# A change to a kernel

A Trainium2 kernel in raw Bass. Each change is traced through the code before it is run; then its result is given, and at the end why.

## The inputs

From the reference program:

~~~python
kernel_name = 'mk_adj_resnorm_d1_adj_r2_861b0e'
_drawn_inputs = setup_inputs
def setup_inputs(seed: int=0):
    np.random.seed(seed)
    _w = jnp.asarray
    def _rec_inputs():
        import jax
        import jax.numpy as jnp
        _gk = jax.random.key(seed)
        x = 7.22e-05 + 1 * jax.random.normal(jax.random.fold_in(_gk, 1), (64, 128, 256), jnp.float32)
        _a = jax.random.bernoulli(jax.random.fold_in(_gk, 2), 0.0625, (64, 128, 128))
        _a = jnp.logical_or(_a, jnp.swapaxes(_a, -1, -2))
        _a = jnp.logical_or(_a, jnp.eye(128, dtype=bool))
        _af = _a.astype(jnp.float32)
        _af = _af * jax.random.uniform(jax.random.fold_in(_gk, 3), (64, 128, 128), jnp.float32, 0.05, 1)
        adj = _af
        return (x, adj)
    x, adj = _rec_inputs()
    def _L0_gnn_setup():
        import jax, jax.numpy as jnp
        import numpy as np
        EPS_LN = 1e-05
        def hypergraph_conv(x, adj, W, b):
            N, C, _ = adj.shape
            H = (adj != 0).astype(x.dtype)
            w = adj.reshape(N, -1)[:, :C]
            xw = jnp.einsum('ncd,hd->nch', x, W)
            Dn = jnp.einsum('nce,ne->nc', H, w)
            Dn = jnp.where(Dn > 0, 1.0 / Dn, 0.0)
            Be = H.sum(axis=1)
            Be = jnp.where(Be > 0, 1.0 / Be, 0.0)
            m = Be[:, :, None] * jnp.einsum('nce,nch->neh', H, xw)
            out = Dn[:, :, None] * jnp.einsum('nce,neh->nch', H, m)
            return out + b
        def layer_norm(x, g, b):
            mu = jnp.mean(x, axis=-1, keepdims=True)
            var = jnp.var(x, axis=-1, keepdims=True)
            return (x - mu) * jax.lax.rsqrt(var + EPS_LN) * g + b
        key = jax.random.key(seed)
        ks = jax.random.split(key, 4)
        N, C, Din, Dh, Dout = (16, 512, 256, 512, 256)
        x = jax.random.normal(ks[0], (N, C, Din), dtype=jnp.float32)
        adj = jax.random.uniform(ks[1], (N, C, C), dtype=jnp.float32, minval=0.1, maxval=1.0)
        W1 = jax.random.normal(ks[2], (Dh, Din), dtype=jnp.float32) * (1.0 / np.sqrt(Din))
        b1 = jnp.zeros((Dh,), dtype=jnp.float32)
        gamma = jnp.ones((Dh,), dtype=jnp.float32)
        beta = jnp.zeros((Dh,), dtype=jnp.float32)
        W2 = jax.random.normal(ks[3], (Dout, Dh), dtype=jnp.float32) * (1.0 / np.sqrt(Dh))
        b2 = jnp.zeros((Dout,), dtype=jnp.float32)
        return {'x': x, 'adj': adj, 'W1': W1, 'b1': b1, 'gamma': gamma, 'beta': beta, 'W2': W2, 'b2': b2}
    _L0_gnn_all = _L0_gnn_setup()
    _L0_gnn_in = {k: v for k, v in _L0_gnn_all.items() if k in ('W1', 'b1', 'gamma', 'beta', 'W2', 'b2')}
    del _L0_gnn_all
    return {'x': x, 'adj': adj, 'L0_gnn_W1': _L0_gnn_in['W1'], 'L0_gnn_b1': _L0_gnn_in['b1'], 'L0_gnn_gamma': _L0_gnn_in['gamma'], 'L0_gnn_beta': _L0_gnn_in['beta'], 'L0_gnn_W2': _L0_gnn_in['W2'], 'L0_gnn_b2': _L0_gnn_in['b2']}
def setup_inputs(seed=0):
    import zlib
    import numpy as np
    out = dict(_drawn_inputs(seed))
    spreads = {'L0_gnn_b1': (0.0, 0.1),
     'L0_gnn_gamma': (1.0, 0.2),
     'L0_gnn_beta': (0.0, 0.1),
     'L0_gnn_b2': (0.0, 0.342)}
    factors = {}
    for name, (base, spread) in spreads.items():
        noise = np.random.default_rng([zlib.crc32(name.encode()), seed]).standard_normal(out[name].shape)
        drawn = base * np.exp(spread * noise) if base else spread * noise
        out[name] = jnp.asarray(drawn.astype(out[name].dtype))
    for name, factor in factors.items():
        out[name] = (out[name] * factor).astype(out[name].dtype)
    return out
~~~

## The kernel

This version passes the check below. Parts that the changes do not touch are left out, as marked.

~~~python
from contextlib import ExitStack
import concourse.bass as bass
from concourse import mybir
ALU = mybir.AluOpType
ACT = mybir.ActivationFunctionType
AX = mybir.AxisListType
F32 = mybir.dt.float32
F32R = mybir.dt.float32r
BF16 = mybir.dt.bfloat16
P = 128
PER = 4
BANK = 512
EPS = 1e-5
WARM_UP = 30
TINY = 1.1754944e-38
def hypergraph_block(nc, x, adj, W1, b1, gamma, beta, W2, b2, out):
    N, C, DIN = x.shape
    HID = W1.shape[0]
    DOUT = W2.shape[0]
    KD, KH = DIN // P, HID // P
    GROUPS = N // PER
    assert C == P and DIN == DOUT == 2 * P and HID == BANK and GROUPS % 2 == 0
# ... lines 23 to 26 left out
    with ExitStack() as ctx:
        def sb(name, shape, dt=F32):
            return ctx.enter_context(nc.sbuf_tensor(name, shape, dt))
        def sem(name):
            return ctx.enter_context(nc.semaphore(name))
        ident = sb("ident", [P, P])
        ident_b = sb("ident_b", [P, P], BF16)
        ones = sb("ones", [P, P])
# ... lines 35 to 52 left out
        h_sb = sb("h_sb", [P, PER, P], BF16)
        hw_sb = sb("hw_sb", [P, PER, P])
        degree = sb("degree", [P, 4, PER])
        hd_sb = sb("hd_sb", [P, PER, P])
        ht_sb = sb("ht_sb", [P, PER, P])
        members = sb("members", [P, PER])
        binv = sb("binv", [P, 2, PER])
        htdb_sb = sb("htdb_sb", [P, PER, P])
        at_sb = sb("at_sb", [P, PER, P])
        at_hi = sb("at_hi", [P, 2, PER, P], F32R)
        at_lo = sb("at_lo", [P, 2, PER, P], F32R)
# ... lines 64 to 70 left out
        q_sb = sb("q_sb", [P, PER * P])
        q_scratch = sb("q_scratch", [P, PER, P])
# ... lines 73 to 83 left out
        rstd2 = sb("rstd2", [P, PER])
        shift2 = sb("shift2", [P, PER])
        bank_h = ctx.enter_context(nc.psum_tensor("bank_h", [P, BANK], F32))
        bank_hd = ctx.enter_context(nc.psum_tensor("bank_hd", [P, BANK], F32))
        bank_v = ctx.enter_context(nc.psum_tensor("bank_v", [P, 2, BANK], F32))
        bank_g = ctx.enter_context(nc.psum_tensor("bank_g", [P, PER, BANK], F32))
        bank_h_bf = bank_h[:, :].bitcast(BF16)
        SUM = DOUT
# ... lines 92 to 96 left out
        consts_ready = sem("consts_ready")
# ... lines 98 to 101 left out
        w2_ready, beta_ready, c2_made = sem("w2_ready"), sem("beta_ready"), sem("c2_made")
        c2_ready = sem("c2_ready")
        degree_step, d_ready = sem("degree_step"), sem("d_ready")
        hd_ready, h_turned, hd_turned = sem("hd_ready"), sem("h_turned"), sem("hd_turned")
        ht_ready, b_step, b_ready, htdb_ready = sem("ht_ready"), sem("b_step"), sem("b_ready"), sem("htdb_ready")
        h_ready, at_made, at_ready = sem("h_ready"), sem("at_made"), sem("at_ready")
        at_hi_ready, at_lo_ready = sem("at_hi_ready"), sem("at_lo_ready")
        g_hi_ready, g_lo_ready = sem("g_hi_ready"), sem("g_lo_ready")
        u_made, u_hi_ready, u_lo_ready = sem("u_made"), sem("u_hi_ready"), sem("u_lo_ready")
        v_made, relu_ready, sq_ready = sem("v_made"), sem("relu_ready"), sem("sq_ready")
        r_hi_ready, r_lo_ready = sem("r_hi_ready"), sem("r_lo_ready")
        sq0_ready, pairs_ready = sem("sq0_ready"), sem("pairs_ready")
        q_ready, q_turned, q_summed = sem("q_ready"), sem("q_turned"), sem("q_summed")
        g_made, stat1_step, var1_ready, rstd1_ready = sem("g_made"), sem("stat1_step"), sem("var1_ready"), sem("rstd1_ready")
        g_ready, y_made = sem("g_ready"), sem("y_made")
        xb_ready, z_ready = sem("xb_ready"), sem("z_ready")
# ... lines 118 to 122 left out
        def graph(n):
            return slice(n * P, (n + 1) * P)
        def graphs(half):
            return slice(0, PER) if half is None else slice(half * (PER // 2), (half + 1) * (PER // 2))
        def each(half):
            return range(PER)[graphs(half)]
        def arrival(i, odd, times):
            return (i - odd) * (8 * times) + 16 * times
        def pipeline(eng, step):
            for i in range(3):
                step(i, i % 2, first=(i == 0))
            with eng.Fori(0, GROUPS // 2 - 3) as t:
                step(t * 2 + 3, 1)
                step(t * 2 + 4, 0)
            for i in range(GROUPS - 3, GROUPS):
                step(i, i % 2, ahead=min(GROUPS - 1 - i, 2))
        block = ctx.enter_context(nc.Block())
        @block.sync
        def _(sp):
            def load_adj(i, odd):
                sp.dma_start(adj_sb[:, odd], adj_dram[:, bass.ds(i * PER, PER)]).then_inc(adj_in[odd], 16)
                row = adj[bass.ds(i * PER, PER), 0, :].unsqueeze(0).to_broadcast([P, PER, P])
                sp.dma_start(w_sb[:, odd], row).then_inc(adj_in[odd], 16)
            def load_x(i, odd):
                sp.dma_start(x_sb[:, odd], x_dram[:, bass.ds(i * PER, PER)]).then_inc(x_in[odd], 16)
            def load_ahead(i, odd):
                sp.wait_ge(d_ready, i + 1)
                load_adj(i + 2, odd)
                sp.wait_ge(u_made, (i + 1) * KD)
                sp.wait_ge(xb_ready, i + 1)
                load_x(i + 2, odd)
            def store(i, odd, half=None):
                part, n = graphs(half), len(each(half))
                sp.wait_ge(out_ready, i + (half or 0) + 1)
                sp.dma_start(out_dram[:, bass.ds(i * PER + part.start, n)],
                             z_sb[:, odd, part]).then_inc(stored[odd], 16)
            load_adj(0, 0)
            sp.dma_start(w1_raw[:, :, :], W1.rearrange("(k p) d -> p k d", p=P)).then_inc(weights_in[1], 16)
            sp.dma_start(w2_raw[:, :, :], W2.rearrange("(k p) h -> p k h", p=P)).then_inc(weights_in[2], 16)
            load_x(0, 0)
            load_adj(1, 1)
            sp.dma_start(b2_half[:, :], b2.unsqueeze(0).to_broadcast([P, DOUT])).then_inc(weights_in[3], 16)
            load_x(1, 1)
            load_ahead(0, 0)
            load_ahead(1, 1)
            with sp.Fori(0, GROUPS // 2 - 2) as t:
                load_ahead(t * 2 + 2, 0)
                store(t * 2, 0)
                load_ahead(t * 2 + 3, 1)
                store(t * 2 + 1, 1)
            for i in range(GROUPS - 4, GROUPS - 1):
                store(i, i % 2)
            for half in range(2):
                store(GROUPS - 1, 1, half)
            sp.wait_ge(stored[0], 8 * GROUPS)
            sp.wait_ge(stored[1], 8 * GROUPS + 16)
        @block.tensor
        def _(pe):
            def turn_h(j, first=False):
                pe.wait_ge(h_ready, j + 1)
                if not first:
                    pe.wait_ge(at_hi_ready, j)
                    if not isinstance(j, int) or j >= 2:
                        pe.wait_ge(q_summed, j - 1)
                for n in range(PER):
                    mm = pe.transpose(bank_h_bf[:, graph(n)], h_sb[:, n], ident_b[:, :])
                mm.then_inc(h_turned, 1)
            def turn_hd(j):
                pe.wait_ge(hd_ready, j + 1)
                pe.wait_ge(htdb_ready, j * 2)
                for n in range(PER):
                    mm = pe.transpose(bank_hd[:, graph(n)], hd_sb[:, n], ident[:, :])
                mm.then_inc(hd_turned, 1)
            def make_at(j):
                pe.wait_ge(ht_ready, j + 1)
                pe.wait_ge(htdb_ready, j * 2 + 2)
                for n in range(PER):
                    mm = pe.matmul(bank_h[:, graph(n)], ht_sb[:, n], htdb_sb[:, n], start=True, stop=True)
                mm.then_inc(at_made, 1)
            def make_u(j, odd, bank_free):
                pe.wait_ge(at_ready, j + 1)
                pe.wait_ge(x_in[odd], arrival(j, odd, 1))
                for c in range(KD):
                    bank_free(c)
                    for n in range(PER):
                        mm = pe.matmul(bank_v[:, c, graph(n)], x_sb[:, odd, n, graph(c)], at_sb[:, n],
                                       start=True, stop=True)
                    mm.then_inc(u_made, 1)
# ... lines 211 to 224 left out
            def start_g(i, n, chunks):
                for k in chunks:
                    pe.matmul(bank_g[:, n, 0:W2COLS], r_hi[:, k, graph(n)], w2_hi[:, k], start=(k == 0), stop=False)
                    pe.matmul(bank_g[:, n, 0:DOUT], r_hi[:, k, graph(n)], w2_lo[:, k], start=False, stop=False,
                              skip_group_check=True)
            def make_g(i, n, last=False):
                if n == 0:
                    pe.wait_ge(r_hi_ready, (i + 1) * KH)
                start_g(i, n, range(KH // 2 if n == 0 else 0, KH))
                if n == 0:
                    pe.wait_ge(r_lo_ready, (i + 1) * KH)
                for k in range(KH):
                    mm = pe.matmul(bank_g[:, n, 0:W2COLS], r_lo[:, k, graph(n)], w2_hi[:, k], start=False,
                                   stop=(k == KH - 1))
                if n == PER - 1 or (last and n == PER // 2 - 1):
                    mm.then_inc(g_made, 1)
            def turn_q(i, ahead):
                if ahead:
                    pe.wait_ge(at_hi_ready, i + 2)
                pe.wait_ge(q_ready, i + 1)
                for n in range(PER):
                    mm = pe.transpose(bank_h[:, graph(n)], q_sb[:, graph(n)], ident[:, :])
                mm.then_inc(q_turned, 1)
            def make_y(i, odd, half, bank_free):
                pe.wait_ge(at_lo_ready, i + 1)
                pe.wait_ge(g_lo_ready, i * 2 + (half + 1))
                bank_free()
                for n in each(half):
                    for m, (a, g) in enumerate(((at_hi, g_hi), (at_hi, g_lo), (at_lo, g_hi))):
                        mm = pe.matmul(bank_v[:, half, (n % 2) * DOUT:(n % 2 + 1) * DOUT], a[:, odd, n], g[:, n],
                                       start=(m == 0), stop=(m == 2))
                mm.then_inc(y_made, 1)
            pe.wait_ge(consts_ready, 2)
            for _ in range(WARM_UP):
                pe.transpose(bank_hd[:, :].bitcast(BF16)[:, graph(0)], ident_b[:, :], ident_b[:, :])
            turn_h(0, first=True)
            pe.wait_ge(weights_in[1], 16)
            for c in range(KD):
                for k in range(KH):
                    mm = pe.transpose(bank_g[:, c, graph(k)], w1_raw[:, k, graph(c)], ident[:, :])
            mm.then_inc(w1_turned, 1)
            pe.wait_ge(weights_in[0], 48)
            pe.transpose(bank_v[:, 0, 0:3 * KH], vec_rows[:, :], ident[0:3 * KH, 0:3 * KH]).then_inc(vec_turned, 1)
            turn_hd(0)
            pe.wait_ge(weights_in[2], 16)
            for k in range(KH):
                for c in range(KD):
                    mm = pe.transpose(bank_g[:, 2 + k // 2, (k % 2) * DOUT + c * P:(k % 2) * DOUT + (c + 1) * P],
                                      w2_raw[:, c, graph(k)], ident[:, :])
            mm.then_inc(w2_turned, 1)
            make_at(0)
            make_u(0, 0, lambda c: pe.wait_ge(vec_ready, 1))
            def sum_w2():
                pe.wait_ge(w2_scaled, 1)
                pe.wait_ge(consts_ready, 3)
                for k in range(KH):
                    mm = pe.matmul(bank_g[:, 0, 0:DOUT], ones[:, :], w2_g[:, k], start=(k == 0), stop=(k == KH - 1))
                mm.then_inc(w2_summed, 1)
            def make_c2():
                pe.wait_ge(beta_ready, 1)
                pe.wait_ge(w2_t_ready, 1)
                for k in range(KH):
                    mm = pe.matmul(bank_g[:, 1, 0:DOUT], beta_b[:, k], w2_t[:, k], start=(k == 0), stop=(k == KH - 1))
                mm.then_inc(c2_made, 1)
            def step(i, odd, first=False, ahead=2):
                for k in range(KH):
                    if first and k == 0:
                        pe.wait_ge(w1_ready, 1)
                    make_v(i, k)
                    if first and k == 1:
                        sum_w2()
                    if ahead and k == 1:
                        turn_h(i + 1)
                        turn_hd(i + 1)
                if first:
                    make_c2()
                else:
                    make_y(i - 1, 1 - odd, 0, lambda: pe.wait_ge(relu_ready, i * KH + 3))
                    pe.wait_ge(r_hi_ready, i * KH + 2)
                    start_g(i, 0, range(KH // 2))
                    make_y(i - 1, 1 - odd, 1, lambda: pe.wait_ge(relu_ready, i * KH + 4))
                if ahead:
                    make_at(i + 1)
                if first:
                    pe.wait_ge(r_hi_ready, KH // 2)
                    pe.wait_ge(w2_ready, 1)
                    start_g(i, 0, range(KH // 2))
                make_g(i, 0)
                if ahead:
                    if first:
                        make_u(i + 1, 1 - odd, lambda c: pe.wait_ge(relu_ready, KH - 1 + c))
                    else:
                        make_u(i + 1, 1 - odd, lambda c: pe.wait_ge(z_ready, i * 2 - 1 + c))
                if first:
                    pe.wait_ge(c2_ready, 1)
                make_g(i, 1, last=not ahead)
                turn_q(i, ahead)
                make_g(i, 2)
                make_g(i, 3)
            pipeline(pe, step)
            for half in range(2):
                pe.wait_ge(g_ready, (GROUPS - 1) * 2 + half + 1)
                for n in each(half):
                    mm = pe.matmul(bank_v[:, half, (n % 2) * DOUT:(n % 2 + 1) * DOUT], at_sb[:, n], g_sb[:, n],
                                   start=True, stop=True)
                mm.then_inc(y_made, 1)
        @block.scalar
        def _(act):
            def make_hd(j):
                act.wait_ge(d_ready, j + 1)
                act.wait_ge(hd_turned, j)
                for n in range(PER):
                    ins = nc.scalar.activation(hd_sb[:, n], h_sb[:, n], ACT.Copy, scale=degree[:, 3, n:n + 1])
                ins.then_inc(hd_ready, 1)
            def read_ht(j):
                act.wait_ge(h_turned, j + 1)
                act.wait_ge(at_made, j)
                act.wait_ge(b_ready, j)
                for n in range(PER):
                    ins = nc.scalar.activation(ht_sb[:, n], bank_h_bf[:, graph(n)], ACT.Copy,
                                               accum_out=members[:, n:n + 1])
                ins.then_inc(ht_ready, 1)
            def read_htdb(j, half):
                if half == 0:
                    act.wait_ge(hd_turned, j + 1)
                    act.wait_ge(b_ready, j + 1)
                for n in each(half):
                    ins = nc.scalar.activation(htdb_sb[:, n], bank_hd[:, graph(n)], ACT.Copy,
                                               scale=binv[:, 1, n:n + 1])
                ins.then_inc(htdb_ready, 1)
            def read_at(j, odd):
                act.wait_ge(at_made, j + 1)
                act.wait_ge(at_lo_ready, j)
                nc.scalar.activation(at_sb[:, :, :].rearrange("p n c -> p (n c)"), bank_h[:, :],
                                     ACT.Copy).then_inc(at_ready, 1)
            def read_at_hi(j, odd):
                nc.scalar.activation(at_hi[:, odd].rearrange("p n c -> p (n c)"), bank_h[:, :],
                                     ACT.Copy).then_inc(at_hi_ready, 1)
            def split_u(j):
                for c in range(KD):
                    act.wait_ge(u_made, j * KD + (c + 1))
                    nc.scalar.activation(u_hi[:, c], bank_v[:, c], ACT.Copy).then_inc(u_hi_ready, 1)
            def relu(i, k, first):
                act.wait_ge(v_made, i * KH + (k + 1))
                if not first:
                    act.wait_ge(r_lo_ready, i * KH + (k + 1 - KH))
                    if k == 0:
                        act.wait_ge(pairs_ready, i * 2 - 1)
                nc.scalar.activation(r_sb[:, k], bank_v[:, k % 2], ACT.Relu,
                                     bias=vec[:, k:k + 1]).then_inc(relu_ready, 1)
            def square(i, k, first):
                act.wait_ge(relu_ready, i * KH + (k + 1))
                if not first:
                    act.wait_ge(pairs_ready, i * 2 + (k // 2 - 1))
                nc.scalar.activation(sq_sb[:, k], r_sb[:, k], ACT.Square).then_inc(sq_ready if k else sq0_ready, 1)
            def normalise(i, odd):
                act.wait_ge(shift2_ready, i + 1)
                for n in range(PER):
                    ins = nc.scalar.activation(z_sb[:, odd, n], z_sb[:, odd, n], ACT.Identity,
                                               bias=shift2[:, n:n + 1], scale=rstd2[:, n:n + 1])
                ins.then_inc(out_ready, 1)
            def sum_q(i):
                act.wait_ge(q_turned, i + 1)
                if not isinstance(i, int) or i >= 1:
                    act.wait_ge(var1_ready, i)
                for n in range(PER):
                    ins = nc.scalar.activation(q_scratch[:, n], bank_h[:, graph(n)], ACT.Copy,
                                               accum_out=sum_sq[:, n:n + 1])
                ins.then_inc(q_summed, 1)
            for n, v in enumerate((b1, gamma, beta)):
                act.dma_start(vec_rows[n * KH:(n + 1) * KH, :],
                              v.rearrange("(k p) -> k p", p=P)).then_inc(weights_in[0], 16)
            read_ht(0)
            act.wait_ge(vec_turned, 1)
            nc.scalar.activation(vec[:, :], bank_v[:, 0, 0:3 * KH], ACT.Copy).then_inc(vec_ready, 1)
            read_htdb(0, 0)
            read_htdb(0, 1)
            act.wait_ge(w1_turned, 1)
            nc.scalar.activation(w1_hi[:, :, :], bank_g[:, 0:KD], ACT.Copy).then_inc(w1_hi_ready, 1)
            read_at(0, 0)
            read_at_hi(0, 0)
            split_u(0)
            make_hd(1)
            act.wait_ge(vec_ready, 1)
            def step(i, odd, first=False, ahead=2):
                relu(i, 0, first)
                if not ahead:
                    square(i, 0, first)
                relu(i, 1, first)
                if first:
                    act.wait_ge(w2_scaled, 1)
                    nc.scalar.activation(w2_t[:, :, :].rearrange("p k o -> p (k o)"),
                                         bank_g[:, 2:4].rearrange("p b o -> p (b o)"), ACT.Copy).then_inc(w2_t_ready, 1)
                if ahead:
                    read_ht(i + 1)
                else:
                    square(i, 1, first)
                if first:
                    act.wait_ge(w2_centred, 1)
                    nc.scalar.activation(w2_hi[:, :, 0:DOUT], w2_g[:, :, :], ACT.Copy).then_inc(w2_hi_ready, 1)
                relu(i, 2, first)
                if ahead:
                    read_htdb(i + 1, 0)
                else:
                    square(i, 2, first)
                relu(i, 3, first)
                if ahead:
                    read_htdb(i + 1, 1)
                    square(i, 1, first)
                    square(i, 2, first)
                    read_at(i + 1, 1 - odd)
                square(i, 3, first)
                if ahead:
                    read_at_hi(i + 1, 1 - odd)
                    split_u(i + 1)
                if not isinstance(i, int) or i >= 2:
                    normalise(i - 2, odd)
                sum_q(i)
                if ahead == 2:
                    make_hd(i + 2)
            pipeline(act, step)
            normalise(GROUPS - 2, 0)
        @block.vector
        def _(dve):
            def make_h(j, odd):
                dve.wait_ge(adj_in[odd], arrival(j, odd, 2))
                dve.wait_ge(h_turned, j)
                nc.vector.tensor_scalar(h_sb[:, :, :], adj_sb[:, odd], 0.0, None,
                                        ALU.not_equal).then_inc(h_ready, 1)
# ... lines 454 to 458 left out
            def guard_d(j):
                dve.wait_ge(degree_step, j * 3 + 1)
                nc.vector.tensor_scalar(degree[:, 1], degree[:, 0], TINY, None, ALU.max).then_inc(degree_step, 1)
            def invert_d(j):
                dve.wait_ge(degree_step, j * 3 + 2)
                nc.vector.reciprocal(degree[:, 2], degree[:, 1]).then_inc(degree_step, 1)
            def select_d(j):
                dve.wait_ge(degree_step, j * 3 + 3)
                dve.wait_ge(hd_ready, j)
                nc.vector.scalar_tensor_tensor(out=degree[:, 3], in0=degree[:, 0], scalar=0.0, in1=degree[:, 2],
                                               op0=ALU.is_gt, op1=ALU.mult).then_inc(d_ready, 1)
            def make_d(j, odd):
                make_h(j, odd)
                guard_d(j)
                invert_d(j)
                select_d(j)
            def make_b(j):
                dve.wait_ge(ht_ready, j + 1)
                nc.vector.tensor_scalar(binv[:, 0], members[:, :], 1.0, None, ALU.max).then_inc(b_step, 1)
                dve.wait_ge(b_step, j + 1)
                dve.wait_ge(htdb_ready, j * 2)
                nc.vector.reciprocal(binv[:, 1], binv[:, 0]).then_inc(b_ready, 1)
            def split_u(j, chunks=range(KD)):
                for c in chunks:
                    dve.wait_ge(u_hi_ready, j * KD + (c + 1))
                    nc.vector.tensor_tensor(u_lo[:, c], bank_v[:, c], u_hi[:, c].bitcast(F32),
                                            ALU.subtract).then_inc(u_lo_ready, 1)
            def make_var1(i, half=None):
                part, done = graphs(half), i + (half or 0)
                dve.wait_ge(g_made, done + 1)
                nc.vector.tensor_scalar(stat1[:, 0, part], bank_g[:, part, SUM], 1.0 / HID, None,
                                        ALU.mult).then_inc(stat1_step, 1)
                dve.wait_ge(stat1_step, done * 3 + 1)
                nc.vector.tensor_tensor(stat1[:, 1, part], stat1[:, 0, part], stat1[:, 0, part],
                                        ALU.mult).then_inc(stat1_step, 1)
                dve.wait_ge(q_summed, i + 1)
                dve.wait_ge(stat1_step, done * 3 + 2)
                nc.vector.scalar_tensor_tensor(out=stat1[:, 2, part], in0=sum_sq[:, part], scalar=1.0 / HID,
                                               in1=stat1[:, 1, part], op0=ALU.mult,
                                               op1=ALU.subtract).then_inc(stat1_step, 1)
                dve.wait_ge(stat1_step, done * 3 + 3)
                nc.vector.tensor_scalar(stat1[:, 3, part], stat1[:, 2, part], 0.0, EPS, ALU.max,
                                        ALU.add).then_inc(var1_ready, 1)
# ... lines 502 to 518 left out
            def split_r(i, k):
                dve.wait_ge(r_hi_ready, i * KH + (k + 1))
                nc.vector.tensor_tensor(r_lo[:, k], r_sb[:, k], r_hi[:, k].bitcast(F32),
                                        ALU.subtract).then_inc(r_lo_ready, 1)
# ... lines 523 to 548 left out
            def make_var2(i, half=None):
                part, done = graphs(half), i + (half or 0)
                dve.wait_ge(out_ready, i)
                dve.wait_ge(stats_ready, i * 2 + (2 if half is None else half + 1))
                if half is None:
                    dve.sem_inc(vector_passed, 1)
                for n in each(half):
                    ins = nc.vector.bn_aggr(mv_sb[:, n], bn_sb[:, n])
                ins.then_inc(mean2_ready, 1)
                dve.wait_ge(mean2_ready, done + 1)
                nc.vector.tensor_scalar(mean2[:, part], mv_sb[:, part, 0], -1.0, None, ALU.mult)
                nc.vector.tensor_scalar(var2[:, part], mv_sb[:, part, 1], EPS, None, ALU.add).then_inc(var2_ready, 1)
            make_d(0, 0)
            dve.wait_ge(d_ready, 1)
            for n in range(PER):
                ins = nc.vector.tensor_scalar(hd_sb[:, n], h_sb[:, n], degree[:, 3, n:n + 1], None, ALU.mult)
            ins.then_inc(hd_ready, 1)
            make_b(0)
            dve.wait_ge(w1_hi_ready, 1)
            nc.vector.tensor_tensor(w1_lo[:, :, :], bank_g[:, 0:KD], w1_hi[:, :, :].bitcast(F32),
                                    ALU.subtract).then_inc(w1_ready, 1)
            make_d(1, 1)
            split_u(0)
            dve.wait_ge(w2_turned, 1)
            dve.wait_ge(vec_ready, 1)
            for k in range(KH):
                ins = nc.vector.tensor_scalar(w2_g[:, k], bank_g[:, 2 + k // 2, (k % 2) * DOUT:(k % 2 + 1) * DOUT],
                                              vec[:, KH + k:KH + k + 1], None, ALU.mult)
            ins.then_inc(w2_scaled, 1)
            def centre_w2():
                dve.wait_ge(w2_summed, 1)
# ... lines 580 to 583 left out
            def split_w2():
                dve.wait_ge(w2_hi_ready, 1)
                nc.vector.tensor_tensor(w2_lo[:, :, :], w2_g[:, :, :], w2_hi[:, :, 0:DOUT].bitcast(F32),
                                        ALU.subtract).then_inc(w2_ready, 1)
            def read_c2():
                dve.wait_ge(c2_made, 1)
                nc.vector.tensor_copy(c2[:, :], bank_g[:, 1, 0:DOUT]).then_inc(c2_ready, 1)
            def step(i, odd, first=False, ahead=2):
                if first:
                    centre_w2()
                else:
                    make_var1(i - 1)
                    if not isinstance(i, int) or i >= 2:
                        make_var2(i - 2)
                    read_g(i - 1)
                split_r(i, 0)
                if ahead:
                    make_b(i + 1)
                if not first:
                    split_g(i - 1)
                split_r(i, 1)
                if first:
                    split_w2()
                split_r(i, 2)
                if not ahead:
                    sum_pair(i, 0)
                    split_r(i, 3)
# ... lines 611 to 633 left out
                if ahead == 2:
                    invert_d(i + 2)
                    select_d(i + 2)
            pipeline(dve, step)
            make_var1(GROUPS - 1, 0)
            make_var2(GROUPS - 2)
            make_var1(GROUPS - 1, 1)
# ... lines 641 to 687 left out
            def split_r(i, k):
                pool.wait_ge(relu_ready, i * KH + (k + 1))
                pool.sem_inc(pool_passed, 1)
                nc.gpsimd.tensor_scalar(r_hi[:, k], r_sb[:, k], 1.0, 1.0, ALU.mult, ALU.mult).then_inc(r_hi_ready, 1)
# ... lines 692 to 711 left out
            def square(i, first):
                if not first:
                    pool.wait_ge(pairs_ready, i * 2 - 1)
                pool.wait_ge(relu_ready, i * KH + 1)
                nc.gpsimd.tensor_tensor(sq_sb[:, 0], r_sb[:, 0], r_sb[:, 0], ALU.mult).then_inc(sq0_ready, 1)
            def step(i, odd, first=False, ahead=2):
                if not first:
                    inverse_std1(i - 1)
                split_r(i, 0)
                if not first:
                    split_g(i - 1)
                split_r(i, 1)
                split_r(i, 2)
                split_r(i, 3)
                if ahead:
                    square(i, first)
                if not isinstance(i, int) or i >= 2:
                    inverse_std2(i - 2)
                add_b2(i, odd, None if first else i * 2 - 2)
                if ahead:
                    split_at(i + 1, 1 - odd)
# ... lines 733 to 739 left out
_INS = ["x", "adj", "L0_gnn_W1", "L0_gnn_b1", "L0_gnn_gamma", "L0_gnn_beta", "L0_gnn_W2", "L0_gnn_b2"]
def kernel(**inputs):
# ... lines 742 to 747 left out
    for name in _INS:
        a = _np.ascontiguousarray(inputs[name])
        arrays[f"in_{name}_dram"] = a
        args.append(nc.dram_tensor(f"in_{name}_dram", a.shape, _mybir.dt.from_np(a.dtype), kind="ExternalInput").ap())
    args.append(nc.dram_tensor("out_dram", inputs["x"].shape, _mybir.dt.float32, kind="ExternalOutput").ap())
# ... lines 753 to 756 left out
~~~

## The check

Each version is built for the chip and then run in the instruction-level simulator with its race detector on. The run must end, and the outputs must be finite and agree with the reference within bounds. A version can fail by a data race, a semaphore race, a deadlock, NaN or inf, wrong values, a read of memory that it has not written, or a refusal by the build. The simulator fills memory that was never written with NaN and refuses most reads of bytes that still belong to an earlier tile.

## Change 1, to the kernel above

~~~diff
--- before.py
+++ after.py
@@ -53,11 +53,12 @@
         h_sb = sb("h_sb", [P, PER, P], BF16)
         hw_sb = sb("hw_sb", [P, PER, P])
         degree = sb("degree", [P, 4, PER])
-        hd_sb = sb("hd_sb", [P, PER, P])
+        drow_sb = sb("drow_sb", [P, 2, PER, P])
+        diag_sb = sb("diag_sb", [P, PER, P])
         ht_sb = sb("ht_sb", [P, PER, P])
         members = sb("members", [P, PER])
         binv = sb("binv", [P, 2, PER])
-        htdb_sb = sb("htdb_sb", [P, PER, P])
+        htb_sb = sb("htb_sb", [P, PER, P])
         at_sb = sb("at_sb", [P, PER, P])
         at_hi = sb("at_hi", [P, 2, PER, P], F32R)
         at_lo = sb("at_lo", [P, 2, PER, P], F32R)
@@ -84,7 +85,7 @@
         rstd2 = sb("rstd2", [P, PER])
         shift2 = sb("shift2", [P, PER])
         bank_h = ctx.enter_context(nc.psum_tensor("bank_h", [P, BANK], F32))
-        bank_hd = ctx.enter_context(nc.psum_tensor("bank_hd", [P, BANK], F32))
+        bank_q = ctx.enter_context(nc.psum_tensor("bank_q", [P, BANK], F32))
         bank_v = ctx.enter_context(nc.psum_tensor("bank_v", [P, 2, BANK], F32))
         bank_g = ctx.enter_context(nc.psum_tensor("bank_g", [P, PER, BANK], F32))
         bank_h_bf = bank_h[:, :].bitcast(BF16)
@@ -102,8 +103,11 @@
         w2_ready, beta_ready, c2_made = sem("w2_ready"), sem("beta_ready"), sem("c2_made")
         c2_ready = sem("c2_ready")
         degree_step, d_ready = sem("degree_step"), sem("d_ready")
-        hd_ready, h_turned, hd_turned = sem("hd_ready"), sem("h_turned"), sem("hd_turned")
-        ht_ready, b_step, b_ready, htdb_ready = sem("ht_ready"), sem("b_step"), sem("b_ready"), sem("htdb_ready")
+        diag_ready, diag_summed, drow0_ready = sem("diag_ready"), sem("diag_summed"), sem("drow0_ready")
+        rows_stored = sem("rows_stored")
+        drow_in = [sem("drow_in_even"), sem("drow_in_odd")]
+        h_turned = sem("h_turned")
+        ht_ready, b_step, b_ready, htb_ready = sem("ht_ready"), sem("b_step"), sem("b_ready"), sem("htb_ready")
         h_ready, at_made, at_ready = sem("h_ready"), sem("at_made"), sem("at_ready")
         at_hi_ready, at_lo_ready = sem("at_hi_ready"), sem("at_lo_ready")
         g_hi_ready, g_lo_ready = sem("g_hi_ready"), sem("g_lo_ready")
@@ -136,6 +140,7 @@
                 step(t * 2 + 4, 0)
             for i in range(GROUPS - 3, GROUPS):
                 step(i, i % 2, ahead=min(GROUPS - 1 - i, 2))
+        d_rows = nc.dram_tensor("d_rows", [GROUPS, PER, P], F32, kind="Internal").ap()
         block = ctx.enter_context(nc.Block())
         @block.sync
         def _(sp):
@@ -145,12 +150,19 @@
                 sp.dma_start(w_sb[:, odd], row).then_inc(adj_in[odd], 16)
             def load_x(i, odd):
                 sp.dma_start(x_sb[:, odd], x_dram[:, bass.ds(i * PER, PER)]).then_inc(x_in[odd], 16)
-            def load_ahead(i, odd):
-                sp.wait_ge(d_ready, i + 1)
-                load_adj(i + 2, odd)
-                sp.wait_ge(u_made, (i + 1) * KD)
-                sp.wait_ge(xb_ready, i + 1)
-                load_x(i + 2, odd)
+            def load_x_ahead(i, odd):
+                sp.wait_ge(u_made, (i - 1) * KD)
+                sp.wait_ge(xb_ready, i - 1)
+                load_x(i, odd)
+            def turn_d(j, odd, load=True):
+                sp.wait_ge(d_ready, j + 1)
+                with nc.allow_non_contiguous_dma(reason="2 KB in all"):
+                    sp.dma_start(d_rows[bass.ds(j, 1)].rearrange("o n c -> c (o n)"),
+                                 degree[:, 3]).then_inc(rows_stored, 16)
+                if load:
+                    load_adj(j + 2, odd)
+                sp.wait_ge(rows_stored, j * 16)
+                sp.dma_start(drow_sb[:, odd], d_rows[bass.ds(j, 1)].to_broadcast([P, PER, P])).then_inc(drow_in[odd], 16)
             def store(i, odd, half=None):
                 part, n = graphs(half), len(each(half))
                 sp.wait_ge(out_ready, i + (half or 0) + 1)
@@ -163,41 +175,42 @@
             load_adj(1, 1)
             sp.dma_start(b2_half[:, :], b2.unsqueeze(0).to_broadcast([P, DOUT])).then_inc(weights_in[3], 16)
             load_x(1, 1)
-            load_ahead(0, 0)
-            load_ahead(1, 1)
-            with sp.Fori(0, GROUPS // 2 - 2) as t:
-                load_ahead(t * 2 + 2, 0)
-                store(t * 2, 0)
-                load_ahead(t * 2 + 3, 1)
-                store(t * 2 + 1, 1)
-            for i in range(GROUPS - 4, GROUPS - 1):
-                store(i, i % 2)
+            sp.wait_ge(d_ready, 1)
+            load_adj(2, 0)
+            turn_d(1, 1)
+            def step(i, odd, adj_left=True):
+                if not isinstance(i, int) or i < GROUPS - 2:
+                    load_x_ahead(i + 2, odd)
+                if not isinstance(i, int) or i >= 2:
+                    store(i - 2, odd)
+                if not isinstance(i, int) or i < GROUPS - 2:
+                    turn_d(i + 2, odd, load=adj_left)
+            step(0, 0)
+            step(1, 1)
+            with sp.Fori(0, GROUPS // 2 - 3) as t:
+                step(t * 2 + 2, 0)
+                step(t * 2 + 3, 1)
+            for i in range(GROUPS - 4, GROUPS):
+                step(i, i % 2, adj_left=False)
+            store(GROUPS - 2, 0)
             for half in range(2):
                 store(GROUPS - 1, 1, half)
             sp.wait_ge(stored[0], 8 * GROUPS)
             sp.wait_ge(stored[1], 8 * GROUPS + 16)
         @block.tensor
         def _(pe):
-            def turn_h(j, first=False):
+            def turn_h(j):
                 pe.wait_ge(h_ready, j + 1)
-                if not first:
-                    pe.wait_ge(at_hi_ready, j)
-                    if not isinstance(j, int) or j >= 2:
-                        pe.wait_ge(q_summed, j - 1)
+                if not isinstance(j, int) or j >= 1:
+                    pe.wait_ge(at_ready, j)
                 for n in range(PER):
                     mm = pe.transpose(bank_h_bf[:, graph(n)], h_sb[:, n], ident_b[:, :])
                 mm.then_inc(h_turned, 1)
-            def turn_hd(j):
-                pe.wait_ge(hd_ready, j + 1)
-                pe.wait_ge(htdb_ready, j * 2)
-                for n in range(PER):
-                    mm = pe.transpose(bank_hd[:, graph(n)], hd_sb[:, n], ident[:, :])
-                mm.then_inc(hd_turned, 1)
             def make_at(j):
                 pe.wait_ge(ht_ready, j + 1)
-                pe.wait_ge(htdb_ready, j * 2 + 2)
+                pe.wait_ge(htb_ready, j + 1)
                 for n in range(PER):
-                    mm = pe.matmul(bank_h[:, graph(n)], ht_sb[:, n], htdb_sb[:, n], start=True, stop=True)
+                    mm = pe.matmul(bank_h[:, graph(n)], ht_sb[:, n], htb_sb[:, n], start=True, stop=True)
                 mm.then_inc(at_made, 1)
             def make_u(j, odd, bank_free):
                 pe.wait_ge(at_ready, j + 1)
@@ -238,12 +251,14 @@
                                    stop=(k == KH - 1))
                 if n == PER - 1 or (last and n == PER // 2 - 1):
                     mm.then_inc(g_made, 1)
-            def turn_q(i, ahead):
-                if ahead:
-                    pe.wait_ge(at_hi_ready, i + 2)
+            def turn_q(i):
                 pe.wait_ge(q_ready, i + 1)
+                if isinstance(i, int) and i == 0:
+                    pe.wait_ge(drow0_ready, 1)
+                else:
+                    pe.wait_ge(q_summed, i)
                 for n in range(PER):
-                    mm = pe.transpose(bank_h[:, graph(n)], q_sb[:, graph(n)], ident[:, :])
+                    mm = pe.transpose(bank_q[:, graph(n)], q_sb[:, graph(n)], ident[:, :])
                 mm.then_inc(q_turned, 1)
             def make_y(i, odd, half, bank_free):
                 pe.wait_ge(at_lo_ready, i + 1)
@@ -256,8 +271,8 @@
                 mm.then_inc(y_made, 1)
             pe.wait_ge(consts_ready, 2)
             for _ in range(WARM_UP):
-                pe.transpose(bank_hd[:, :].bitcast(BF16)[:, graph(0)], ident_b[:, :], ident_b[:, :])
-            turn_h(0, first=True)
+                pe.transpose(bank_q[:, :].bitcast(BF16)[:, graph(0)], ident_b[:, :], ident_b[:, :])
+            turn_h(0)
             pe.wait_ge(weights_in[1], 16)
             for c in range(KD):
                 for k in range(KH):
@@ -265,7 +280,9 @@
             mm.then_inc(w1_turned, 1)
             pe.wait_ge(weights_in[0], 48)
             pe.transpose(bank_v[:, 0, 0:3 * KH], vec_rows[:, :], ident[0:3 * KH, 0:3 * KH]).then_inc(vec_turned, 1)
-            turn_hd(0)
+            pe.wait_ge(consts_ready, 3)
+            pe.wait_ge(diag_ready, 1)
+            pe.matmul(bank_q[:, :], ones[:, :], diag_sb[:, :, :], start=True, stop=True).then_inc(diag_summed, 1)
             pe.wait_ge(weights_in[2], 16)
             for k in range(KH):
                 for c in range(KD):
@@ -276,7 +293,6 @@
             make_u(0, 0, lambda c: pe.wait_ge(vec_ready, 1))
             def sum_w2():
                 pe.wait_ge(w2_scaled, 1)
-                pe.wait_ge(consts_ready, 3)
                 for k in range(KH):
                     mm = pe.matmul(bank_g[:, 0, 0:DOUT], ones[:, :], w2_g[:, k], start=(k == 0), stop=(k == KH - 1))
                 mm.then_inc(w2_summed, 1)
@@ -287,28 +303,26 @@
                     mm = pe.matmul(bank_g[:, 1, 0:DOUT], beta_b[:, k], w2_t[:, k], start=(k == 0), stop=(k == KH - 1))
                 mm.then_inc(c2_made, 1)
             def step(i, odd, first=False, ahead=2):
+                if ahead:
+                    turn_h(i + 1)
                 for k in range(KH):
                     if first and k == 0:
                         pe.wait_ge(w1_ready, 1)
                     make_v(i, k)
                     if first and k == 1:
                         sum_w2()
-                    if ahead and k == 1:
-                        turn_h(i + 1)
-                        turn_hd(i + 1)
+                    if ahead and k == 2:
+                        make_at(i + 1)
                 if first:
                     make_c2()
+                    pe.wait_ge(r_hi_ready, KH // 2)
+                    pe.wait_ge(w2_ready, 1)
+                    start_g(i, 0, range(KH // 2))
                 else:
                     make_y(i - 1, 1 - odd, 0, lambda: pe.wait_ge(relu_ready, i * KH + 3))
                     pe.wait_ge(r_hi_ready, i * KH + 2)
                     start_g(i, 0, range(KH // 2))
                     make_y(i - 1, 1 - odd, 1, lambda: pe.wait_ge(relu_ready, i * KH + 4))
-                if ahead:
-                    make_at(i + 1)
-                if first:
-                    pe.wait_ge(r_hi_ready, KH // 2)
-                    pe.wait_ge(w2_ready, 1)
-                    start_g(i, 0, range(KH // 2))
                 make_g(i, 0)
                 if ahead:
                     if first:
@@ -318,7 +332,7 @@
                 if first:
                     pe.wait_ge(c2_ready, 1)
                 make_g(i, 1, last=not ahead)
-                turn_q(i, ahead)
+                turn_q(i)
                 make_g(i, 2)
                 make_g(i, 3)
             pipeline(pe, step)
@@ -330,12 +344,6 @@
                 mm.then_inc(y_made, 1)
         @block.scalar
         def _(act):
-            def make_hd(j):
-                act.wait_ge(d_ready, j + 1)
-                act.wait_ge(hd_turned, j)
-                for n in range(PER):
-                    ins = nc.scalar.activation(hd_sb[:, n], h_sb[:, n], ACT.Copy, scale=degree[:, 3, n:n + 1])
-                ins.then_inc(hd_ready, 1)
             def read_ht(j):
                 act.wait_ge(h_turned, j + 1)
                 act.wait_ge(at_made, j)
@@ -344,22 +352,18 @@
                     ins = nc.scalar.activation(ht_sb[:, n], bank_h_bf[:, graph(n)], ACT.Copy,
                                                accum_out=members[:, n:n + 1])
                 ins.then_inc(ht_ready, 1)
-            def read_htdb(j, half):
-                if half == 0:
-                    act.wait_ge(hd_turned, j + 1)
-                    act.wait_ge(b_ready, j + 1)
-                for n in each(half):
-                    ins = nc.scalar.activation(htdb_sb[:, n], bank_hd[:, graph(n)], ACT.Copy,
-                                               scale=binv[:, 1, n:n + 1])
-                ins.then_inc(htdb_ready, 1)
-            def read_at(j, odd):
-                act.wait_ge(at_made, j + 1)
-                act.wait_ge(at_lo_ready, j)
-                nc.scalar.activation(at_sb[:, :, :].rearrange("p n c -> p (n c)"), bank_h[:, :],
-                                     ACT.Copy).then_inc(at_ready, 1)
+            def make_htb(j):
+                act.wait_ge(b_ready, j + 1)
+                act.wait_ge(at_made, j)
+                for n in range(PER):
+                    ins = nc.scalar.activation(htb_sb[:, n], ht_sb[:, n], ACT.Copy, scale=binv[:, 1, n:n + 1])
+                ins.then_inc(htb_ready, 1)
             def read_at_hi(j, odd):
-                nc.scalar.activation(at_hi[:, odd].rearrange("p n c -> p (n c)"), bank_h[:, :],
-                                     ACT.Copy).then_inc(at_hi_ready, 1)
+                act.wait_ge(at_ready, j + 1)
+                if not isinstance(j, int) or j >= 2:
+                    act.wait_ge(y_made, (j - 1) * 2)
+                nc.scalar.activation(at_hi[:, odd].rearrange("p n c -> p (n c)"),
+                                     at_sb[:, :, :].rearrange("p n c -> p (n c)"), ACT.Copy).then_inc(at_hi_ready, 1)
             def split_u(j):
                 for c in range(KD):
                     act.wait_ge(u_made, j * KD + (c + 1))
@@ -388,7 +392,7 @@
                 if not isinstance(i, int) or i >= 1:
                     act.wait_ge(var1_ready, i)
                 for n in range(PER):
-                    ins = nc.scalar.activation(q_scratch[:, n], bank_h[:, graph(n)], ACT.Copy,
+                    ins = nc.scalar.activation(q_scratch[:, n], bank_q[:, graph(n)], ACT.Copy,
                                                accum_out=sum_sq[:, n:n + 1])
                 ins.then_inc(q_summed, 1)
             for n, v in enumerate((b1, gamma, beta)):
@@ -397,42 +401,34 @@
             read_ht(0)
             act.wait_ge(vec_turned, 1)
             nc.scalar.activation(vec[:, :], bank_v[:, 0, 0:3 * KH], ACT.Copy).then_inc(vec_ready, 1)
-            read_htdb(0, 0)
-            read_htdb(0, 1)
+            make_htb(0)
+            act.wait_ge(diag_summed, 1)
+            nc.scalar.activation(drow_sb[:, 0].rearrange("p n c -> p (n c)"), bank_q[:, :],
+                                 ACT.Copy).then_inc(drow0_ready, 1)
             act.wait_ge(w1_turned, 1)
             nc.scalar.activation(w1_hi[:, :, :], bank_g[:, 0:KD], ACT.Copy).then_inc(w1_hi_ready, 1)
-            read_at(0, 0)
             read_at_hi(0, 0)
             split_u(0)
-            make_hd(1)
             act.wait_ge(vec_ready, 1)
             def step(i, odd, first=False, ahead=2):
+                if ahead:
+                    read_ht(i + 1)
                 relu(i, 0, first)
-                if not ahead:
+                if ahead:
+                    make_htb(i + 1)
+                else:
                     square(i, 0, first)
                 relu(i, 1, first)
                 if first:
                     act.wait_ge(w2_scaled, 1)
                     nc.scalar.activation(w2_t[:, :, :].rearrange("p k o -> p (k o)"),
                                          bank_g[:, 2:4].rearrange("p b o -> p (b o)"), ACT.Copy).then_inc(w2_t_ready, 1)
-                if ahead:
-                    read_ht(i + 1)
-                else:
-                    square(i, 1, first)
-                if first:
                     act.wait_ge(w2_centred, 1)
                     nc.scalar.activation(w2_hi[:, :, 0:DOUT], w2_g[:, :, :], ACT.Copy).then_inc(w2_hi_ready, 1)
+                square(i, 1, first)
                 relu(i, 2, first)
-                if ahead:
-                    read_htdb(i + 1, 0)
-                else:
-                    square(i, 2, first)
+                square(i, 2, first)
                 relu(i, 3, first)
-                if ahead:
-                    read_htdb(i + 1, 1)
-                    square(i, 1, first)
-                    square(i, 2, first)
-                    read_at(i + 1, 1 - odd)
                 square(i, 3, first)
                 if ahead:
                     read_at_hi(i + 1, 1 - odd)
@@ -440,8 +436,6 @@
                 if not isinstance(i, int) or i >= 2:
                     normalise(i - 2, odd)
                 sum_q(i)
-                if ahead == 2:
-                    make_hd(i + 2)
             pipeline(act, step)
             normalise(GROUPS - 2, 0)
         @block.vector
@@ -464,7 +458,10 @@
                 nc.vector.reciprocal(degree[:, 2], degree[:, 1]).then_inc(degree_step, 1)
             def select_d(j):
                 dve.wait_ge(degree_step, j * 3 + 3)
-                dve.wait_ge(hd_ready, j)
+                if not isinstance(j, int) or j >= 2:
+                    dve.wait_ge(rows_stored, (j - 1) * 16)
+                elif j == 1:
+                    dve.wait_ge(diag_ready, 1)
                 nc.vector.scalar_tensor_tensor(out=degree[:, 3], in0=degree[:, 0], scalar=0.0, in1=degree[:, 2],
                                                op0=ALU.is_gt, op1=ALU.mult).then_inc(d_ready, 1)
             def make_d(j, odd):
@@ -476,8 +473,17 @@
                 dve.wait_ge(ht_ready, j + 1)
                 nc.vector.tensor_scalar(binv[:, 0], members[:, :], 1.0, None, ALU.max).then_inc(b_step, 1)
                 dve.wait_ge(b_step, j + 1)
-                dve.wait_ge(htdb_ready, j * 2)
+                dve.wait_ge(htb_ready, j)
                 nc.vector.reciprocal(binv[:, 1], binv[:, 0]).then_inc(b_ready, 1)
+            def make_at_sb(j, odd):
+                dve.wait_ge(at_made, j + 1)
+                if isinstance(j, int) and j == 0:
+                    dve.wait_ge(drow0_ready, 1)
+                else:
+                    dve.wait_ge(drow_in[odd], (j + odd) * 8)
+                    dve.wait_ge(at_lo_ready, j)
+                nc.vector.tensor_tensor(at_sb[:, :, :].rearrange("p n c -> p (n c)"), bank_h[:, :],
+                                        drow_sb[:, odd].rearrange("p n c -> p (n c)"), ALU.mult).then_inc(at_ready, 1)
             def split_u(j, chunks=range(KD)):
                 for c in chunks:
                     dve.wait_ge(u_hi_ready, j * KD + (c + 1))
@@ -560,13 +566,15 @@
                 nc.vector.tensor_scalar(var2[:, part], mv_sb[:, part, 1], EPS, None, ALU.add).then_inc(var2_ready, 1)
             make_d(0, 0)
             dve.wait_ge(d_ready, 1)
+            dve.wait_ge(consts_ready, 2)
             for n in range(PER):
-                ins = nc.vector.tensor_scalar(hd_sb[:, n], h_sb[:, n], degree[:, 3, n:n + 1], None, ALU.mult)
-            ins.then_inc(hd_ready, 1)
+                ins = nc.vector.tensor_scalar(diag_sb[:, n], ident[:, :], degree[:, 3, n:n + 1], None, ALU.mult)
+            ins.then_inc(diag_ready, 1)
             make_b(0)
             dve.wait_ge(w1_hi_ready, 1)
             nc.vector.tensor_tensor(w1_lo[:, :, :], bank_g[:, 0:KD], w1_hi[:, :, :].bitcast(F32),
                                     ALU.subtract).then_inc(w1_ready, 1)
+            make_at_sb(0, 0)
             make_d(1, 1)
             split_u(0)
             dve.wait_ge(w2_turned, 1)
@@ -593,17 +601,18 @@
                     centre_w2()
                 else:
                     make_var1(i - 1)
-                    if not isinstance(i, int) or i >= 2:
-                        make_var2(i - 2)
+                if ahead:
+                    make_b(i + 1)
+                if not first:
                     read_g(i - 1)
                 split_r(i, 0)
-                if ahead:
-                    make_b(i + 1)
                 if not first:
                     split_g(i - 1)
                 split_r(i, 1)
                 if first:
                     split_w2()
+                if ahead:
+                    make_at_sb(i + 1, 1 - odd)
                 split_r(i, 2)
                 if not ahead:
                     sum_pair(i, 0)
@@ -634,6 +643,8 @@
                 if ahead == 2:
                     invert_d(i + 2)
                     select_d(i + 2)
+                if not first and ahead:
+                    make_var2(i - 1)
             pipeline(dve, step)
             make_var1(GROUPS - 1, 0)
             make_var2(GROUPS - 2)
~~~

### Trace

1. Hunks in order.
- Buffers: `hd_sb` goes, `drow_sb` [P,2,4,128] and `diag_sb` come; `htdb_sb` becomes `htb_sb`. PSUM `bank_hd` becomes `bank_q`.
- Semaphores: hd/htdb ones go; `diag_ready`, `diag_summed`, `drow0_ready`, `rows_stored`, `drow_in[2]`, `htb_ready` come.
- DRAM `d_rows` [16,4,128].
- SP: `load_x_ahead`, `turn_d`, a new step order.
- PE: `turn_h` waits changed, `turn_hd` gone, a ones-by-diag matmul, `make_at` after k == 2, `turn_q` into `bank_q`.
- ACT: `make_hd`, `read_htdb`, `read_at` gone; `make_htb` new; `read_at_hi` reads `at_sb`; squares moved.
- DVE: `select_d` waits, `make_at_sb`, prelude diag, `make_b` earlier, `make_var2(i - 1)` at the step's end.

2. Value. Before, the degree factor D scaled `hd_sb` rows, which became columns of `bank_hd`. Now `make_at` gives the sum over e of ht[e,c']·B[e]·ht[e,c], and `make_at_sb` multiplies column c by `drow_sb[p,n,c]`. Group 0: ones.T @ diag puts D[c,n] at (n c) in every partition. Others: `"o n c -> c (o n)"` stores degree[c,3,n] at d_rows[j,n,c], and the broadcast reads it back. Same matrix, transposition included.

3. New operands. `make_at_sb` has one PSUM input and one SBUF input and writes SBUF, within VectorE's single PSUM tensor input as the Trainium skill states. The diag matmul streams 4 x 128 = 512 fp32 columns into one bank. PSUM stays 1+1+2+4 = 8 banks. SBUF grows by 4 KiB per partition (diag replaces hd, drow adds 4 KiB); the total cannot be formed. Whether the builder compares a 3-D moving operand with a 2-D output by shape or by size is not printed.

4. Are the new DMA counts right? First `turn_d` is j = 1: `rows_stored` reaches 16, and SP waits `j * 16` = 16 before reading the row. j = 2 waits 32, j = 15 waits 240. SP issues no second store before the previous wait passes, so only one store is in flight on that semaphore, meeting the skill's warning about two DMAs sharing one. `drow_in[odd]` is waited at `(j + odd) * 8`: j = 1 gives 16, j = 3 gives 32, j = 15 gives 128 after eight loads; even j = 2 gives 16, j = 14 gives 112 after seven. All are exact.

5. Can load j+2 overwrite `drow_sb[:, odd]` before `make_at_sb(j)` reads it? It follows `d_ready` >= j+3, set by `select_d(j + 2)` at the end of DVE step j; `make_at_sb(j)` was in step j-1, on an in-order queue. Moreover at_ready(j) leads through `u_made` and `u_hi_ready` to DVE's own `split_u`. For j = 0, ACT's write is ordered by `drow0_ready` before `make_at_sb(0)`, and load 2 waits `d_ready` 3. Closed.

6. `degree[:, 3]`: DMA j reads it after `d_ready` j+1; `select_d(j)` for j >= 2 waits `rows_stored` (j-1)*16, so store j-1 has landed. Group 0 is read only for `diag_sb`, and `select_d(1)` waits `diag_ready`. The next increment of `rows_stored` needs that `select_d`'s own `d_ready`, so no later increment can satisfy the wait.

7. SP trips, GROUPS = 16. adj 0 and 1 are loaded, then adj 2 after `d_ready` 1, adj 3 in `turn_d(1)`, 4 and 5 in steps 0 and 1, 6 to 15 in the loop (i = 2..11). Steps 12 and 13 run `turn_d(14)` and `turn_d(15)` without a load; steps 14 and 15 only store. Stores 0..13 come in steps 2..15, then 14, then the halves of 15. x: `(i + 2 - 1) * KD` and `xb_ready` i+1 are the old counts, and `store(i - 2)` still follows as before.

8. bank_h. `turn_h(j)` writes over AT(j-1); its only PSUM reader is now `make_at_sb(j-1)`, and `at_ready` j is waited. `make_at(j)` waits `ht_ready` j+1, so the transposed H has been read. The removed `at_hi_ready` and `q_summed` waits guarded readers that moved to `at_sb` and `bank_q`.

9. bank_q. Warm-up and the diag matmul are PE writes in order; ACT reads and sets `drow0_ready`; `turn_q(0)` waits it. Later `turn_q(i)` waits `q_summed` i, the read of group i-1. Closed.

10. ht, members, binv, htb. `read_ht(j)` waits `at_made` j (PE finished with ht and htb) and `b_ready` j. `make_htb(j)` waits `b_ready` j+1, which follows ACT's own `ht_ready` j+1, so the read after write on ACT is semaphore-ordered. `make_b(j)` waits `htb_ready` j before rewriting `binv[:, 1]`.

11. at_sb has three readers before `make_at_sb(j)`: PE `make_u(j-1)`, ACT `read_at_hi(j-1)`, Pool `split_at(j-1)`. PE issues `make_at(j)` after `make_u(j-1)`, and the skill says matmuls complete in program order, so `at_made` j+1 covers the first. `at_lo_ready` j covers Pool. The body of `split_at` is left out, but it must consume `at_hi`, whose readiness follows ACT's read. `at_hi[:, odd]` is rewritten only after `y_made` (j-1)*2: j = 2 waits 2, both halves of group 0. Closed as far as the printed lines go.

12. Is there a cycle in the prelude? DVE diag needs ident (`consts_ready` 2, the count PE uses for it); PE diag needs `diag_ready` and ones at 3 (Pool prelude left out). ACT `make_htb(0)` needs `make_b(0)`, which follows diag. `w1_hi` precedes `read_at_hi(0)`; DVE `w1_lo` precedes `make_at_sb(0)`; PE `make_at(0)` needs `htb_ready` 1. Then `make_d(1, 1)`, and SP `turn_d(1)`. It runs forward.

13. Step 0. PE `turn_h(1)` needs `h_ready` 2 and `at_ready` 1, both from the prelude. v0 and v1 run, then `sum_w2`, v2 after relu 0, and `make_at(1)` needs `htb_ready` 2. ACT `make_htb(1)` follows relu 0 and needs DVE `make_b(1)`, which follows `centre_w2`, itself needing only `sum_w2`. ACT then does relu 1, w2_t and w2_hi; DVE `split_w2`; `make_at_sb(1)` needs `drow_in[1]` 16, already issued. No cycle.

14. Middle, i = 6. DVE `make_b(7)` needs `read_ht(7)`, at the head of ACT's step, and PE `turn_h(7)`, at the head of PE's step. `make_at(7)` needs make_v 2 and `htb_ready` 8, not relu 1. `make_at_sb(7)` needs `turn_d(7)` from SP step 5, behind `store(3)`, whose `normalise(3)` is in ACT step 5. ACT `read_at_hi(7)` waits `y_made` 12, from PE's y(5) in step 6, after relu 3, which precedes it on ACT. Open end to end.

15. `make_var2`. Old: steps 2..15 gave 0..13. New: steps 1..14 give 0..13, since step 15 has ahead = 0; the tail still does 14. It merely crosses the next step's `make_var1`. Its statistics were complete by then already, since only `make_var1` stood between. Its `out_ready` i-1 comes from `normalise(i - 2)` in ACT step i, fed by the preceding step's `make_var2(i - 2)`. Counts hold.

16. Moved squares: `square(i, 2)` before relu 3 waits `pairs_ready` i*2, the previous group's pairs, needed already for q(i-1). The `sq_ready` order 1, 2, 3 is kept.

17. No fault follows from the printed lines. The riskiest new access is the reuse of `drow_sb`/`degree[:, 3]` around the DRAM round trip, closed by `sp.wait_ge(rows_stored, j * 16)`, `drow_in` and `d_ready`. Remaining doubt lies in builder shape checks and the unseen Pool lines. The forecast is a pass.

Verdict before the run: it passes the check (chance of passing: 80 in 100).

### Result

The version passed the check.

## Why change 1 passed

A near version failed with a data race:

~~~text
RaceCondition: Single-core race (core 0)
WRITE(at_hi) without proper synchronization with prior op READ(at_hi) which is PE instruction #198, but this WRITE is only synchronized with PE instructions through #196.
Prior Instruction I-471 :  PE Matmult out=[dt.float32@bank_v_set:[[1024, 128], [1, 256]]] in=[dt.float32r@g_lo_set:[[1024, 128], [1, 256]], dt.float32r@at_hi_set:[[1024, 128], [1, 128]]] start_tensor_calc=False stop_tensor_calc=False tile_size=(128, 128) tile_position=(0, 0) 
[cut]
~~~

From that version to this one:

~~~diff
--- before.py
+++ after.py
@@ -162,6 +162,4 @@
                 if load:
                     load_adj(j + 2, odd)
-                if not isinstance(j, int) or j >= 2:
-                    sp.wait_ge(at_ready, j - 1)
                 sp.wait_ge(rows_stored, j * 16)
                 sp.dma_start(drow_sb[:, odd], d_rows[bass.ds(j, 1)].to_broadcast([P, PER, P])).then_inc(drow_in[odd], 16)
@@ -363,4 +361,6 @@
             def read_at_hi(j, odd):
                 act.wait_ge(at_ready, j + 1)
+                if not isinstance(j, int) or j >= 2:
+                    act.wait_ge(y_made, (j - 1) * 2)
                 nc.scalar.activation(at_hi[:, odd].rearrange("p n c -> p (n c)"),
                                      at_sb[:, :, :].rearrange("p n c -> p (n c)"), ACT.Copy).then_inc(at_hi_ready, 1)
~~~

The easiest break was the reuse of `at_hi[:, odd]`. Group j's write lands in the half that `make_y` reads for group j-2.

In the old kernel `make_at(i + 1)` stood after both `make_y(i - 1, ...)` halves. `read_at` waited `at_made` j + 1 just before `read_at_hi` on the same queue. Matmuls complete in program order (the Trainium skill), so that wait covered the reads.

The change moves `make_at(i + 1)` to `k == 2`, ahead of both `make_y` calls. `at_ready` then says nothing of them, and the `v_made` waits of `relu` also concern matmuls issued earlier.

The line that holds is `act.wait_ge(y_made, (j - 1) * 2)`. Each group adds 2 to `y_made`, so j = 2 waits 2 (group 0 done) and j = 7 waits 12 (groups 0 to 5).

The near version lacked that wait. Its message names a WRITE of `at_hi` against a READ by a PE Matmult that also reads `g_lo` and writes `bank_v`: the second product in `make_y`. The write was ordered with PE only through #196, the read being #198. The writer is not printed in the cut message; it is likely `read_at_hi`. The rule, that a buffer's rewrite must be ordered after its last read, comes from the message.

The trace in hindsight. Step 11 decided it: it found that `at_hi[:, odd]` waits `y_made` (j-1)*2, and step 14 recounted 12 for j = 7 with y(5) after relu 3. Neither says that the moved `make_at` made the wait necessary, and step 17 ranked the `drow_sb` round trip as riskier.

The Pool part of step 11 rests on the left-out `split_at`. Step 13's make_v order and step 15's completed statistics rest on left-out lines too. Step 5's return through `split_u` does as well, though `sp.wait_ge(u_made, (i - 1) * KD)` before each loop `turn_d` gives that order in print.

The pass settles, for the build and simulator, step 3's doubt about a 3-D moving operand against a 2-D output, and the prelude order. It settles nothing about the chip.

To carry over. When a producer matmul is moved earlier on the tensor queue, list the later reads that its semaphore used to cover by program order, and check that each rewrite of those double-buffered operands is still ordered after the last reader, by a wait of its own or through another engine's wait.
